# A change to a kernel

A Trainium2 kernel in raw Bass. Each change is traced through the code before it is run; then its result is given, and at the end why.

## The inputs

From the reference program:

~~~python
kernel_name = 'mk_cond_seq_d2_seqx_r8_f9d781'
~~~

The reference program's inputs, by name, type and shape:

~~~text
x: float32 [4, 256, 256]
pos_BxS: int32 [4, 256]
cond_2048: float32 [4, 256]
L0_cond_ln1_w: float32 [256]
L0_cond_ln1_tw: float32 [256, 256]
L0_cond_ln2_w: float32 [256]
L0_cond_ln2_tw: float32 [256, 256]
L0_cond_Wq: float32 [256, 256]
L0_cond_Wk: float32 [32, 256]
L0_cond_Wv: float32 [32, 256]
L0_cond_Wo: float32 [256, 256]
L0_cond_Wg: float32 [1024, 256]
L0_cond_Wu: float32 [1024, 256]
L0_cond_Wd: float32 [256, 1024]
L1_cond_W_ada: float32 [512, 256]
L1_cond_b_ada: float32 [512]
L1_cond_Wq: float32 [256, 256]
L1_cond_Wkd: float32 [64, 256]
L1_cond_Wku: float32 [64, 64]
L1_cond_Wvu: float32 [64, 64]
L1_cond_Wo: float32 [256, 256]
~~~

## The kernel

This version passes the check below. Parts that the changes do not touch are left out, as marked.

~~~python
from contextlib import ExitStack
import numpy as np
import concourse.bass as bass
from concourse import mybir
ALU = mybir.AluOpType
ACT = mybir.ActivationFunctionType
AX_X = mybir.AxisListType.X
F32 = mybir.dt.float32
F32R = mybir.dt.float32r
BF16 = mybir.dt.bfloat16
I32 = mybir.dt.int32
P = 128
B, S, C = 4, 256, 256
RING = 8
NT = B * S // P
HALVES = S // P
CF = C // P
# ... lines 18 to 35 left out
KCOL = [0, 128, 128 + 37]
# ... lines 37 to 71 left out
def context_rows(layer):
    heads = [((2 * side + slot) * (2, 4)[layer] + k * (1, 2)[layer]) for side in range(2) for k in range(2) for slot in range(2)]
    width = (D0, 2 * D1)[layer]
    return np.concatenate([np.arange(width) + h * (D0, D1)[layer] for h in heads])
def build_two_blocks(nc, d, out):
    with ExitStack() as ctx:
# ... lines 78 to 81 left out
        bank = [ctx.enter_context(nc.psum_tensor(f"bank{i}", [P, 512], F32)) for i in range(8)]
# ... lines 83 to 91 left out
        cond_t = sb("cond_t", [P, CF, B])
        ln_w = sb("ln_w", [P, 8])
# ... lines 94 to 102 left out
        s2 = sb("s2", [P, CF, B])
        s3 = sb("s3", [P, CF, B])
        shift3 = sb("shift3", [P, CF, B])
# ... lines 106 to 129 left out
        tw2 = early[:, CF * C:2 * CF * C].rearrange("p (f o) -> p f o", f=CF)
        w_ada = early[:, 2 * CF * C:4 * CF * C].rearrange("p (f o) -> p f o", f=CF)
# ... lines 132 to 168 left out
        ld_qkv = sem("ld_qkv"); ld_wo0 = sem("ld_wo0"); ld_mlp = [sem(f"ld_mlp{i}") for i in range(2)]
        ld_cond2 = sem("ld_cond2"); ld_l1 = sem("ld_l1"); ld_id = sem("ld_id"); stored = sem("stored")
        const_ready = sem("const_ready")
        split_w = sem("split_w")
        cond1_done = sem("cond1_done"); cond2_done = sem("cond2_done")
        s_ready = sem("s_ready")
# ... lines 175 to 177 left out
        hT_ready = sem("hT_ready"); qkv_done = sem("qkv_done"); v0_done = sem("v0_done")
        rope_mul = sem("rope_mul"); rope_add = sem("rope_add"); hi_done = sem("hi_done"); lo_done = sem("lo_done")
        qk_turned = sem("qk_turned"); qT_act = sem("qT_act"); qT_dve = sem("qT_dve"); kT_done = sem("kT_done")
# ... lines 181 to 189 left out
        c_done = sem("c_done"); cT_done = sem("cT_done"); kv_done = sem("kv_done"); v1_done = sem("v1_done"); kmul_done = sem("kmul_done")
        kadd_done = sem("kadd_done"); khi_done = sem("khi_done"); klo_done = sem("klo_done"); k1_turned = sem("k1_turned"); kT1_act = sem("kT1_act"); kT1_dve = sem("kT1_dve")
        q1_done = sem("q1_done"); q1mul = sem("q1mul"); q1add = sem("q1add"); q1hi = sem("q1hi"); q1lo = sem("q1lo")
        q1_turned = sem("q1_turned"); qT1_act = sem("qT1_act"); qT1_dve = sem("qT1_dve")
        k_ones = sem("k_ones"); v1_filled = sem("v1_filled"); sums_copied = sem("sums_copied"); tok_done = sem("tok_done")
# ... lines 195 to 200 left out
        def turn(layer, b):
            return layer * B + b
        def kT1_copied(n):
            b, c = divmod(n, 3)
            return (kT1_act, b + 1) if c == 1 else (kT1_dve, 2 * b + 1 + c // 2)
        def rows_moved(n):
            return 16 * (n // 2 + 1) if n < B else 16 * (B // 2 + 2 * ((n - B) // 2 + 1))
        BANK_S, BANK_ST, BANK_PV, BANK_CT, BANK_MISC = (0, 1), (2, 3), (4, 5), 6, 7
        SLOTS = B * ST_UNITS
        PV_LAG = 2
        AT_TURN_MAX, AT_COPY_MAX = 4 - ST_UNITS, 5 - ST_UNITS
        AT_SUMS, AT_TOK, AT_NORM = (7, 11), (8, 12), (9, 13)
        AT_TURN, AT_CTXT, AT_OUT, AT_RESIDUAL, AT_SQUARES, AT_SECOND = 14, 15, 16, 17, 18, 19
# ... lines 214 to 223 stand in the diff
        def _(sp):
            def load(dst, name, done, pat=None, **kw):
                src = d[name]
                sp.dma_start(dst, src.rearrange(pat, **kw) if pat else src).then_inc(done, 16)
            load(cond_t[:], "cond_t", ld_cond, "(f p) b -> p f b", p=P)
            load(ln_w[:], "ln_w", ld_cond)
            load(tw1, "tw1", ld_cond, "(f p) o -> p f o", p=P)
            load(hT[:], "x_t", ld_xt, "(f p) t -> p f t", p=P)
            load(w_qkv[:], "w_qkv", ld_qkv, "(f p) o -> p f o", p=P)
            load(w_o0[:], "w_o0", ld_wo0, "(f p) o -> p f o", p=P)
            load(tw2, "tw2", ld_cond2, "(f p) o -> p f o", p=P)
            load(w_ada, "w_ada", ld_cond2, "(f p) o -> p f o", p=P)
            load(rope_q1[:], "c_rope_q", ld_l1, "p h (a c) -> p h a c", a=3)
# ... lines 237 to 241 left out
            for layer in range(2):
                for b in range(B):
# ... lines 244 to 248 left out
                    for par in range(2):
                        at = 64 * par + 3 * D1
                        sp.dma_start(qT1[at:at + 2, b, :, :].bitcast(F32),
# ... lines 252 to 257 left out
        def _(pool):
            pool.memset(minus_half[:], -0.5).then_inc(const_ready, 1)
            pool.memset(v0[:, :, D0:2 * D0], 1.0).then_inc(const_ready, 1)
            pool.wait_ge(ld_id, 48)
            pool.tensor_scalar(ident_r[:], ident[:], 1.0, 1.0, ALU.mult, ALU.mult).then_inc(const_ready, 1)
            for i in range(2):
                pool.tensor_scalar(k_parts[:, i, 3 * D0:4 * D0].rearrange("p (a c) -> p a c", a=2),
                                   ones2[:, :].unsqueeze(1).broadcast_to([P, 2, D1]), 1.0, 1.0,
                                   ALU.mult, ALU.mult).then_inc(k_ones, 1)
            pool.wait_ge(const_ready, 2)
            pool.wait_ge(meansq_done, 1)
            pool.tensor_tensor(rstd[:, 0, :], meansq[:, 0, :], minus_half[:], ALU.pow).then_inc(rstd_done, 1)
            pool.tensor_scalar(ident_b[:], ident[:], 1.0, 1.0, ALU.mult, ALU.mult).then_inc(const_ready, 1)
            pool.tensor_scalar(mask_b[:], mask_f, 1.0, 1.0, ALU.mult, ALU.mult).then_inc(const_ready, 1)
            for t in range(NT):
                n = t % 2
                pool.wait_ge(rope_mul, t + 1)
# ... lines 275 to 277 left out
                pool.tensor_tensor(roped[:, n, :], rope_c[:, n, :], rope_s[:, n, :], ALU.add).then_inc(rope_add, 1)
# ... lines 279 to 285 left out
            def split_chunk(n):
# ... lines 287 to 289 left out
                pool.tensor_scalar(hi, src, 1.0, 1.0, ALU.mult, ALU.mult).then_inc(split_w, 1)
# ... lines 291 to 305 left out
            def around_v1(tiles):
                for tile in tiles:
                    pieces = tile[:, 0:4 * G1 * D1].rearrange("p (g a e) -> p g a e", g=G1, a=4)
                    pool.memset(pieces[:, :, 0:3:2, :], 0.0).then_inc(v1_filled, 1)
                    pool.memset(pieces[:, :, 3, :], 1.0).then_inc(v1_filled, 1)
                    pool.memset(tile[:, 4 * G1 * D1:], 0.0).then_inc(v1_filled, 1)
            def q1_sum(t):
                n = t % 2
                pool.wait_ge(q1mul, t + 1)
                if t >= 2:
                    pool.wait_ge(q1lo, t - 1)
                pool.tensor_tensor(roped[:, n, 0:C], rope_c[:, n, 0:C], rope_s[:, n, 0:C], ALU.add).then_inc(q1add, 1)
# ... lines 318 to 327 left out
            for i in range(2):
                pool.tensor_scalar(k1_parts[i][:, :, :, 3 * D1:4 * D1].rearrange("p m r e -> p (m r) e"),
                                   ones2[:, :].unsqueeze(1).broadcast_to([P, 2 * 3 * G1, D1]), 1.0, 1.0,
                                   ALU.mult, ALU.mult).then_inc(k_ones, 1)
# ... lines 332 to 344 left out
        def _(pe):
            def mm(o, l, r, start=True, stop=True):
                return pe.matmul(o, l, r, start=start, stop=stop, skip_group_check=True)
            pe.wait_ge(ld_cond, 48)
            for f in range(CF):
                for k in range(CF):
                    last = mm(bank[7][:, B * f:B * f + B], tw1[:, k, f * P:(f + 1) * P], cond_t[:, k, :], k == 0, k == CF - 1)
            last.then_inc(cond1_done, 1)
            def project0(t):
                n = t % 2
                pe.wait_ge(hT_ready, t // 2 + 1)
                if t >= 2:
                    pe.wait_ge(rope_mul, t - 1)
                    pe.wait_ge(v0_done, t - 1)
                for k in range(CF):
                    last = mm(bank[n][:, 0:QK0 + D0], hT[:, k, t * P:(t + 1) * P], w_qkv[:, k, :], k == 0, k == CF - 1)
                last.then_inc(qkv_done, 1)
            def turn0(t):
                n = t % 2
                pe.wait_ge(lo_done, t + 1)
                if t == 0:
                    pe.wait_ge(const_ready, 3)
                    pe.wait_ge(k_ones, 2)
                if t >= 2:
                    pe.wait_ge(qT_act, t - 1)
                    pe.wait_ge(qT_dve, t - 1)
                for h in range(H0):
                    parts = q0_parts[:, n, h].rearrange("p a c -> p (a c)")
                    last = mm(bank[2 + 2 * n + h // 4][0:3 * D0, (h % 4) * P:(h % 4 + 1) * P], parts, ident_r[:])
                    if h == 3:
                        last.then_inc(qk_turned, 1)
                last.then_inc(qk_turned, 1)
# ... lines 377 to 411 stand in the diff
                    half, pair = divmod(u, 4)
                    for j in range(2):
                        last = mm(o[:, j * S:(j + 1) * S], qT[0:3 * D0, b, 2 * pair + j, half * P:(half + 1) * P],
                                  kT[0:3 * D0, b * S:(b + 1) * S])
                else:
                    r = slice(64 * (u % 2), 64 * (u % 2) + 3 * D1)
                    if u < 4:
                        pair0, count, q0, kc, width, mc = 4 * (u // 2), 4, 0, 0, P, 0
                    else:
                        pair0, count, q0, kc, width, mc = 2 * ((u - 4) // 2), 2, P, KCOL[1], WIDE, P
                    og = o[:].rearrange("p (j c) -> p j c", j=count)[:, :, 0:width]
                    mm(og, ident_b[:], mask_b[:, mc:mc + width].unsqueeze(1).broadcast_to([P, count, width]), True, False)
                    for j in range(count):
                        last = mm(og[:, j, :], qT1[r, b, pair0 + j, q0:q0 + P], kT1[b][r, (pair0 + j) // 2, kc:kc + width], False, True)
                last.then_inc(s_done, 1)
            def turn_max(layer, b):
# ... lines 428 to 436 stand in the diff
                        pe.wait_ge(x1_done, layer * B + max(0, b - 2))
                for half in range(HALVES):
                    m = 2 * (H0, H1)[layer]
                    last = mm(bank[BANK_MISC][0:m, half * P:(half + 1) * P], max_parts[:, n % 2, half, 0:m], ident_r[:])
                last.then_inc(mt_done, 1)
            def scores_t(layer, b, i):
                unit = st_unit(layer, b, i)
# ... lines 444 to 449 stand in the diff
                if layer == 0:
                    pair, kh = 2 * side + slot, second
                    last = mm(o[:], kT[0:3 * D0 + 2, b * S + kh * P:b * S + (kh + 1) * P],
                              qT[0:3 * D0 + 2, b, 2 * pair:2 * pair + 2, :])
                else:
                    g, par = 2 * side + slot, second
                    r = slice(64 * par, 64 * par + 3 * D1 + 2)
                    og = o[:].rearrange("p (j q) -> p j q", j=2)
                    mm(og, ident_b[:], mask_b[:, P + WIDE:].unsqueeze(1).broadcast_to([P, 2, S]), True, False)
                    for (q0, q1), kc in zip(QUERIES, KCOL):
                        last = mm(og[:, :, q0:q1], kT1[b][r, g, kc:kc + P], qT1[r, b, 2 * g:2 * g + 2, q0:q1], False, True)
                last.then_inc(st_done, 1)
# ... lines 462 to 472 stand in the diff
                if layer == 0:
                    mm(o, v0[:, 2 * b + second, :], p.rearrange("p k s q -> p s k q"), second == 0, second == 1).then_inc(pv_done, 1)
                    return
                g = 2 * side + slot
                for c, (q0, q1) in enumerate(QUERIES):
                    half = q0 // P
                    last = mm(o[:, half, :, q0 % P:q1 - half * P], v1[b][c][:, (4 * g + 1 - second) * D1:(4 * g + 5 - second) * D1],
                              p[:, :, half, q0 % P:q1 - half * P], second == 0 and c == 0, second == 1)
                last.then_inc(pv_done, 1)
            def turn_sums(layer, b, side):
                n = 2 * turn(layer, b) + side
                pe.wait_ge(sums_copied, n + 1)
                if side:
# ... lines 486 to 491 stand in the diff
            def turn_ctx(layer, b):
                n = turn(layer, b)
                pe.wait_ge(ctx_done, 2 * n + 2)
                for side in range(2):
                    for half in range(HALVES):
                        last = pe.transpose(bank[BANK_CT][:, (2 * side + half) * P:(2 * side + half + 1) * P],
                                            ctxs[:, side, half * P:(half + 1) * P], ident[:])
                last.then_inc(ct_done, 1)
            def out_proj(layer, b):
                n = turn(layer, b)
                pe.wait_ge(ctxT_done, n + 1)
                pe.wait_ge(mt_copied, layer * B + min(b + 3, B))
                if n:
                    pe.wait_ge(x1_done, n)
                if layer == 0 and b == 0:
                    pe.wait_ge(ld_wo0, 16)
                w = w_o0 if layer == 0 else w_o1
                for half in range(HALVES):
# ... lines 510 to 519 stand in the diff
                        scores_t(layer, *divmod(slot, ST_UNITS))
                    for b, u in score_units(layer, slot):
                        scores(layer, b, u)
                    if slot % 2 == 1:
                        for unit in (slot - PV_LAG - 1, slot - PV_LAG):
                            if 0 <= unit < SLOTS:
                                pv(layer, *divmod(unit, ST_UNITS))
                    for b in due(slot, AT_TURN_MAX):
                        turn_max(layer, b)
                    for side in range(2):
                        for b in due(slot, AT_TOK[side]):
                            turn_sums(layer, b, side)
                    for b in due(slot, AT_TURN):
# ... lines 533 to 538 stand in the diff
                if t == 0:
                    pe.wait_ge(x1_done, B)
                if t >= 2:
                    pe.wait_ge(hlo_done, t - 1)
                for k in range(CF):
                    last = pe.transpose(bank[6 + t % 2][:, k * P:(k + 1) * P], xn[:, t % 2, k * P:(k + 1) * P], ident[:])
                last.then_inc(xnT_done, 1)
            def three(o, hi_l, lo_l, hi_r, lo_r, first, last):
                mm(o, hi_l, hi_r, first, False)
                mm(o, lo_l, hi_r, False, False)
                return mm(o, hi_l, lo_r, False, last)
            def gate_up(c, j):
                n = c * NI + j
# ... lines 552 to 584 left out
            def latent(c):
# ... lines 586 to 588 left out
                for k in range(CF):
                    last = mm(bank[(0, 6)[c]][0:LATENT, :], w_kd[:, k, :], hT[:, k, c * 512:(c + 1) * 512], k == 0, k == 1)
                last.then_inc(c_done, 1)
            def keys_values(b):
                pe.wait_ge(cT_done, 5 * (2 * (b // 2) + 2))
                if b:
                    pe.wait_ge(kmul_done, b)
                    pe.wait_ge(v1_done, b)
                else:
                    pe.wait_ge(silu_done, 2 * NI)
                for c in range(3):
                    last = mm(bank[1][:, c * P:(c + 1) * P], cT[:, b, c, :], w_kv)
                last.then_inc(kv_done, 1)
            def turn_k1(b, c):
# ... lines 603 to 609 left out
                for g in range(G1):
                    parts = k1_parts[b % 2][:, c * G1 + g].rearrange("p r e -> p (r e)")
                    last = mm(bank[2 + n % 2][:, g * P:(g + 1) * P], parts, ident_r[:])
                last.then_inc(k1_turned, 1)
            def project_q1(t):
# ... lines 615 to 621 left out
                if t >= 3:
                    pe.wait_ge(q1mul, t - 1)
                for k in range(CF):
                    last = mm(bank[BANK_Q1[t]][:, 0:C], hT[:, k, t * P:(t + 1) * P], w_q1[:, k, :], k == 0, k == 1)
                last.then_inc(q1_done, 1)
            def turn_q1(t):
# ... lines 628 to 630 left out
                for hb in range(2):
                    if t:
                        pe.wait_ge((qT1_act, qT1_dve)[hb], t)
                    for j in range(4):
                        pair = 4 * hb + j
                        parts = q1_parts[:, t % 2, 2 * pair:2 * pair + 2].rearrange("p h a c -> p (h a c)")
                        last = mm(bank[4 + hb][:, j * P:(j + 1) * P], parts, ident_r[:])
# ... lines 638 to 669 left out
            latent(1)
            turn_k1(1, 0)
            turn_k1(1, 1)
            keys_values(2)
            turn_k1(1, 2)
            for t in range(NT):
                if t + 2 < NT:
                    project_q1(t + 2)
                turn_q1(t)
                if t in (0, 2):
                    turn_k1(2 + t // 2, 0)
                    turn_k1(2 + t // 2, 1)
                if t in (1, 3):
# ... lines 683 to 688 stand in the diff
            act.dma_start(pos_i[:], d["pos"]).then_inc(ld_tab, 16)
            act.dma_start(inv_freq[:], d["c_inv_freq"]).then_inc(ld_tab, 16)
            act.dma_start(x[:], d["x"].rearrange("b (h p) f -> p (b h) f", p=P)).then_inc(ld_x, 16)
            act.dma_start(ident[:], d["c_ident"]).then_inc(ld_id, 16)
            act.dma_start(ones2[:], d["c_ones"]).then_inc(ld_id, 16)
            act.dma_start(mask_f, d["c_mask"]).then_inc(ld_id, 16)
            act.wait_ge(prep, PREP_ARG)
            act.activation(trig, arg, ACT.Sin).then_inc(trig_done, 1)
            act.wait_ge(ld_x, 16)
            for t in range(NT):
                if t:
                    act.wait_ge(sumsq_done, t)
                act.activation(squares, x[:, t, :], ACT.Square, accum_out=sumsq[:, 0, t:t + 1]).then_inc(sumsq_done, 1)
# ... lines 702 to 710 left out
            def value0(t):
                act.wait_ge(rope_mul, t + 1)
                if t == 0:
                    act.wait_ge(rstd_done, 1)
                act.activation(v0[:, t, 0:D0], bank[t % 2][:, QK0:QK0 + D0], ACT.Copy, scale=rstd[:, 0, t:t + 1]).then_inc(v0_done, 1)
            def qT0(t):
                act.wait_ge(qk_turned, 3 * t + 1)
                act.activation(qT[0:3 * D0, t // 2, 0:4, (t % 2) * P:(t % 2 + 1) * P],
                               bank[2 + 2 * (t % 2)][0:3 * D0, :].rearrange("p (h c) -> p h c", h=4), ACT.Copy).then_inc(qT_act, 1)
                act.wait_ge(qk_turned, 3 * t + 3)
                act.activation(kT[:, t * P:(t + 1) * P], bank[6][:, 0:P], ACT.Copy).then_inc(kT_done, 1)
# ... lines 722 to 729 left out
            def exp(layer, b, i):
                unit = st_unit(layer, b, i)
                act.wait_ge(st_done, unit + 1)
                if unit == 0:
                    act.wait_ge(const_ready, 5)
# ... lines 735 to 738 left out
            def copy_sums(layer, b, side):
                n = 2 * turn(layer, b) + side
                act.wait_ge(pv_done, st_unit(layer, b, 4 * side + 3) + 1)
                if n >= 2:
                    act.wait_ge(tok_done, n - 1)
                act.activation(sums_v[:, side, :], bank[BANK_PV[side]][:], ACT.Copy).then_inc(sums_copied, 1)
            def copy_ctxT(layer, b):
# ... lines 746 to 749 left out
                act.activation(ctxT[:].rearrange("p k q -> p (k q)"), bank[BANK_CT][:], ACT.Copy).then_inc(ctxT_done, 1)
# ... lines 751 to 755 left out
            def attention(layer):
                for slot in range(SLOTS + AT_SQUARES - ST_UNITS + 1):
                    if slot < SLOTS:
                        exp(layer, *divmod(slot, ST_UNITS))
                    for side in range(2):
                        for b in due(slot, AT_SUMS[side]):
                            copy_sums(layer, b, side)
                    for b in due(slot, AT_CTXT):
                        copy_ctxT(layer, b)
                    if layer == 0:
                        for b in due(slot, AT_SQUARES):
                            sumsq1(b)
            attention(0)
            def h_hi_part(t):
                act.wait_ge(xnT_done, t + 1)
                for k in range(CF):
                    last = act.activation(h_hi[:, k, t * P:(t + 1) * P], bank[6 + t % 2][:, k * P:(k + 1) * P], ACT.Copy,
                                          scale=s2[:, k, t // 2:t // 2 + 1])
# ... lines 774 to 784 left out
            act.wait_ge(s_ready, 8)
            for t in range(4):
                h_hi_part(t)
            for c in range(2):
                for j in range(NI):
                    silu_part(c, j)
                    if j or c:
                        act_hi_part(*divmod(c * NI + j - 1, NI))
# ... lines 793 to 795 left out
            def h1_part(t):
                act.wait_ge(lnT_done, t + 1)
                for k in range(CF):
                    act.activation(hT[:, k, t * P:(t + 1) * P], bank[6 + t % 2][:, k * P:(k + 1) * P], ACT.Identity,
                                   scale=s3[:, k, t // 2:t // 2 + 1], bias=shift3[:, k, t // 2:t // 2 + 1]).then_inc(h1_done, 1)
            def latent_copies(c):
# ... lines 802 to 804 left out
                for (tile, at, keys) in ((0, 0, slice(0, 128)), (1, 0, slice(0, 65, 64)), (1, 2, slice(96, 222)),
                                         (2, 0, slice(131, 256)), (2, 125, slice(0, 129, 64))):
                    width = len(range(keys.start, keys.stop, keys.step or 1))
                    act.activation(dst[:, :, tile, at:at + width], src[:, :, keys], ACT.Copy).then_inc(cT_done, 2)
            def values1(b):
# ... lines 810 to 814 left out
                last.then_inc(v1_done, 1)
# ... lines 816 to 831 left out
            def qT1_copy(t):
                act.wait_ge(q1_turned, 2 * t + 1)
                act.activation(qT1[:, t // 2, 0:4, (t % 2) * P:(t % 2 + 1) * P],
                               bank[4][:].rearrange("p (h c) -> p h c", h=4), ACT.Copy).then_inc(qT1_act, 1)
            def kT1_copy(b):
                act.wait_ge(k1_turned, 3 * b + 2)
                act.activation(kT1[b][:, :, KCOL[1]:KCOL[1] + P], bank[2 + (3 * b + 1) % 2][:].rearrange("p (g k) -> p g k", g=G1),
                               ACT.Copy).then_inc(kT1_act, 1)
# ... lines 840 to 868 left out
        def _(dve):
# ... lines 870 to 876 left out
            step(dve.tensor_tensor(ang, pos_f[:].unsqueeze(2).broadcast_to([P, NT, D0 // 2]),
                                   inv_freq[:].unsqueeze(1).broadcast_to([P, NT, D0 // 2]), ALU.mult))
            for i in range(2):
                step(dve.tensor_scalar(turns[:, i], ang, 1.0 / TWO_PI, 0.25 * i, ALU.mult, ALU.add))
            step(dve.tensor_scalar(turns, turns, ROUND, ROUND, ALU.add, ALU.subtract))
            for i in range(2):
                step(dve.scalar_tensor_tensor(arg[:, i], turns[:, i], -PI_C1, ang, ALU.mult, ALU.add))
            step(dve.scalar_tensor_tensor(arg, turns, -PI_C2, arg, ALU.mult, ALU.add))
            step(dve.scalar_tensor_tensor(arg, turns, -PI_C3, arg, ALU.mult, ALU.add))
            step(dve.tensor_scalar(arg[:, 1], arg[:, 1], float(np.pi / 2), None, ALU.add))
# ... lines 887 to 889 left out
            for f in range(CF):
                last = dve.tensor_scalar(s1[:, f, :], bank[7][:, B * f:B * f + B], 1.0, ln_w[:, f:f + 1], ALU.add, ALU.mult)
                last.then_inc(s_ready, 1)
            dve.wait_ge(s_ready, 2)
            dve.wait_ge(ld_xt, 16)
            for b in range(B):
                for f in range(CF):
                    last = dve.tensor_scalar(hT[:, f, b * S:(b + 1) * S], hT[:, f, b * S:(b + 1) * S], s1[:, f, b:b + 1], None, ALU.mult)
                last.then_inc(hT_ready, 1)
            dve.wait_ge(sumsq_done, NT)
            dve.tensor_scalar(meansq[:, 0, :], sumsq[:, 0, :], 1.0 / C, EPS0, ALU.mult, ALU.add).then_inc(meansq_done, 1)
# ... lines 901 to 903 left out
            dve.tensor_tensor(cos0[:], trig[:, 1], r, ALU.mult).then_inc(table_ready, 1)
            dve.tensor_tensor(sin0[:, :, 1, :], trig[:, 0], r, ALU.mult).then_inc(table_ready, 1)
            dve.scalar_tensor_tensor(sin0[:, :, 0, :], trig[:, 0], -1.0, r, ALU.mult, ALU.mult).then_inc(table_ready, 1)
            def rope0(t):
                n = t % 2
                dve.wait_ge(qkv_done, t + 1)
                if t == 0:
                    dve.wait_ge(table_ready, 3)
                if t >= 2:
                    dve.wait_ge(rope_add, t - 1)
                heads = bank[n][:, 0:QK0].rearrange("p (m c) -> p m c", c=D0 // 2)
                halves = bank[n][:, 0:QK0].rearrange("p (m a c) -> p m a c", a=2, c=D0 // 2)
                dve.tensor_tensor(rope_c[:, n, :].rearrange("p (m c) -> p m c", c=D0 // 2), heads,
                                  cos0[:, t, :].unsqueeze(1).broadcast_to([P, 2 * (H0 + 1), D0 // 2]), ALU.mult)
                dve.tensor_tensor(rope_s[:, n, :].rearrange("p (m a c) -> p m a c", a=2, c=D0 // 2), halves[:, :, ::-1, :],
                                  sin0[:, t, :, :].unsqueeze(1).broadcast_to([P, H0 + 1, 2, D0 // 2]), ALU.mult).then_inc(rope_mul, 1)
            def lo0(t):
                n = t % 2
                dve.wait_ge(hi_done, t + 1)
                q = q0_parts[:, n]
                dve.tensor_tensor(q[:, :, 1, :], roped[:, n, 0:H0 * D0].rearrange("p (h c) -> p h c", h=H0), q[:, :, 0, :], ALU.subtract)
                dve.tensor_tensor(k_parts[:, n, 2 * D0:3 * D0], roped[:, n, H0 * D0:QK0], k_parts[:, n, 0:D0], ALU.subtract).then_inc(lo_done, 1)
            def qkT0(t):
# ... lines 927 to 948 stand in the diff
                dve.wait_ge(s_done, unit + 1)
                o = bank[BANK_S[unit % 2]]
                if u == 0 and n >= 2:
                    dve.wait_ge(max_split, n - 1)
                if layer == 0:
                    half, pair = divmod(u, 4)
                    dst, src = neg_max[:, n % 2, half * H0 + 2 * pair:half * H0 + 2 * pair + 2], o[:].rearrange("p (j c) -> p j c", j=2)
                else:
                    pairs = neg_max[:, n % 2, :].rearrange("p (a n r) -> p a n r", a=HALVES, r=2)[:, :, :, u % 2]
                    if u < 4:
                        dst, src = pairs[:, 0, 4 * (u // 2):4 * (u // 2) + 4], o[:].rearrange("p (j c) -> p j c", j=4)
                    else:
                        v = (u - 4) // 2
                        dst, src = pairs[:, 1, 2 * v:2 * v + 2], o[:].rearrange("p (j c) -> p j c", j=2)[:, :, 0:WIDE]
                dve.tensor_reduce(dst, src, AX_X, ALU.max, negate=True).then_inc(max_done, 1)
# ... lines 964 to 985 left out
            def normalise(layer, b, side):
                n = 2 * turn(layer, b) + side
# ... lines 988 to 990 left out
                part = bank[BANK_CT][:].rearrange("p (g r e) -> p g r e", g=8, e=D1)
                r = recip[:, side, :].rearrange("p (g r) -> p g r", r=2)
                dst = ctxs[:, side, :].rearrange("p (g r e) -> p g r e", g=8, e=D1)
                if layer == 0:
                    r = r[:, :, 0:1]
                    src = part[:, :, 2:3, 0]
                else:
                    src = part[:, :, 2:4, 0]
                dve.reciprocal(r, src).then_inc(recip_done, 1)
                dve.wait_ge(recip_done, n + 1)
                if layer == 0:
                    dve.tensor_tensor(dst.rearrange("p g r e -> p g (r e)"), part[:, :, 0:2, :].rearrange("p g r e -> p g (r e)"),
                                      r.broadcast_to([P, 8, D0]), ALU.mult).then_inc(ctx_done, 1)
                else:
                    dve.tensor_tensor(dst, part[:, :, 0:2, :], r.unsqueeze(3).broadcast_to([P, 8, 2, D1]), ALU.mult).then_inc(ctx_done, 1)
            def residual(layer, b):
# ... lines 1007 to 1017 stand in the diff
                        row_max(layer, b, u)
                        if u == S_UNITS[layer] - 1:
                            split_max(layer, b)
                    for b in due(slot, AT_COPY_MAX):
                        copy_max(layer, b)
                    for side in range(2):
                        for b in due(slot, AT_NORM[side]):
                            normalise(layer, b, side)
                    for b in due(slot, AT_RESIDUAL):
                        residual(layer, b)
                    if layer == 0:
                        for b in due(slot, AT_SECOND):
                            second_norm(b)
# ... lines 1031 to 1036 stand in the diff
                if t >= 2:
                    dve.wait_ge(xnT_done, t - 1)
                dve.tensor_scalar(xn[:, t % 2, :], x[:, t, :], rstd[:, 1, t:t + 1], None, ALU.mult).then_inc(xn_done, 1)
            def h_lo_part(t):
                dve.wait_ge(hhi_done, t + 1)
                sl = slice(t * P, (t + 1) * P)
                for k in range(CF):
                    last = dve.scalar_tensor_tensor(h_lo[:, k, sl], bank[6 + t % 2][:, k * P:(k + 1) * P], s2[:, k, t // 2:t // 2 + 1],
                                                    h_hi[:, k, sl], ALU.mult, ALU.subtract)
                last.then_inc(hlo_done, 1)
            def product(c, j):
                n = c * NI + j
                dve.wait_ge(up_done, n + 1)
# ... lines 1050 to 1053 left out
                dve.tensor_tensor(prod[:, n % 2, :], bank[2 + n % 2][:], silu[:, n % 2, :], ALU.mult).then_inc(prod_done, 1)
# ... lines 1055 to 1059 left out
            def residual2(t):
                dve.wait_ge(down_done, t + 1)
                dve.tensor_tensor(x[:, t, :], bank[4 + t % 2][:, 0:C], x[:, t, :], ALU.add).then_inc(x2_done, 1)
            def layer_norm(t):
# ... lines 1064 to 1068 left out
                dve.tensor_scalar(meansq[:, 2, t:t + 1], mean_var[:, t, 1:2], EPS1, None, ALU.add).then_inc(meansq_done, 1)
            def scale_ln(t):
# ... lines 1071 to 1075 left out
                dve.tensor_scalar(xn[:, t % 2, :], x[:, t, :], mean_var[:, t, 0:1], rstd[:, 2, t:t + 1], ALU.subtract, ALU.mult).then_inc(ln_done, 1)
            dve.wait_ge(s_ready, 8)
# ... lines 1078 to 1098 left out
            def rope_k(b):
                dve.wait_ge(v1_done, b + 1)
# ... lines 1101 to 1103 left out
                for c in range(3):
                    kc = k[:, c, :]
                    dve.tensor_tensor(rope_kc[:, c, :].rearrange("p (m e) -> p m e", e=D1 // 2), kc.rearrange("p (m e) -> p m e", e=D1 // 2),
                                      rope_k1[:, c, 0:1, :].broadcast_to([P, 2 * G1, D1 // 2]), ALU.mult)
                    last = dve.tensor_tensor(rope_ks[:, c, :].rearrange("p (m a e) -> p m a e", a=2, e=D1 // 2),
                                             kc.rearrange("p (m a e) -> p m a e", a=2, e=D1 // 2)[:, :, ::-1, :],
                                             rope_k1[:, c, 1:3, :].unsqueeze(1).broadcast_to([P, G1, 2, D1 // 2]), ALU.mult)
                last.then_inc(kmul_done, 1)
                dve.wait_ge(kmul_done, b + 1)
# ... lines 1113 to 1115 left out
                dve.tensor_tensor(roped_k, rope_kc, rope_ks, ALU.add).then_inc(kadd_done, 1)
# ... lines 1117 to 1121 left out
            def kT1_copy(b, c):
                dve.wait_ge(k1_turned, 3 * b + c + 1)
                src = bank[2 + (3 * b + c) % 2][:].rearrange("p (g k) -> p g k", g=G1)
                at = KCOL[1] + P - KCOL[2] if c == 2 else 0
                dve.tensor_copy(kT1[b][:, :, KCOL[c] + at:KCOL[c] + P], src[:, :, at:P]).then_inc(kT1_dve, 1)
            def rope_q(t):
# ... lines 1128 to 1132 left out
                dve.tensor_tensor(rope_c[:, n, 0:C].rearrange("p (m c) -> p m c", c=D1 // 2), q.rearrange("p (m c) -> p m c", c=D1 // 2),
                                  rope_q1[:, n, 0:1, :].broadcast_to([P, 2 * H1, D1 // 2]), ALU.mult)
                dve.tensor_tensor(rope_s[:, n, 0:C].rearrange("p (m a c) -> p m a c", a=2, c=D1 // 2),
                                  q.rearrange("p (m a c) -> p m a c", a=2, c=D1 // 2)[:, :, ::-1, :],
                                  rope_q1[:, n, 1:3, :].unsqueeze(1).broadcast_to([P, H1, 2, D1 // 2]), ALU.mult).then_inc(q1mul, 1)
            def qT1_copy(t):
                dve.wait_ge(q1_turned, 2 * t + 2)
                dve.tensor_copy(qT1[:, t // 2, 4:8, (t % 2) * P:(t % 2 + 1) * P],
                                bank[5][:].rearrange("p (h c) -> p h c", h=4)).then_inc(qT1_dve, 1)
# ... lines 1142 to 1166 left out
            kT1_copy(1, 0)
            kT1_copy(1, 2)
            rope_k(2)
            k1_lo(2)
            for t in range(NT):
                if t + 2 < NT:
                    rope_q(t + 2)
                if t == 2:
                    k1_lo(3)
                qT1_copy(t)
                if t in (0, 2):
                    kT1_copy(2 + t // 2, 0)
                if t in (1, 3):
# ... lines 1180 to 1185 stand in the diff
    import numpy as _np
    import concourse.bacc as _bacc
    from concourse import mybir as _mybir
    from concourse.bass_utils import run_bass_kernel_spmd as _run
    a = {k: _np.asarray(v) for k, v in inputs.items()}
    l0 = lambda n: a["L0_cond_" + n]
    l1 = lambda n: a["L1_cond_" + n]
    col = lambda v: v.reshape(-1, P).T
    laid = {
        "x": a["x"],
        "x_t": a["x"].reshape(B * S, C).T,
        "pos": a["pos_BxS"].reshape(NT, P).T,
        "cond_t": a["cond_2048"].T,
        "ln_w": _np.concatenate([col(l0("ln1_w")), col(l0("ln2_w")), col(l1("b_ada"))], axis=1),
        "tw1": l0("ln1_tw").T, "tw2": l0("ln2_tw").T, "w_ada": l1("W_ada").T,
# ... lines 1201 to 1209 left out
    for name, v in laid.items():
# ... lines 1211 to 1217 left out
~~~

## The check

Each version is built for the chip and then run in the instruction-level simulator with its race detector on. The run must end, and the outputs must be finite and agree with the reference within bounds. A version can fail by a data race, a semaphore race, a deadlock, NaN or inf, wrong values, a read of memory that it has not written, or a refusal by the build. The simulator fills memory that was never written with NaN and refuses most reads of bytes that still belong to an earlier tile. The race detector takes semaphore waits and drains, with what follows from them, as order. Queue order serves between TensorE's matmuls and transposes, except in the row-tile case below; on another engine it does not order a compute instruction's write after an earlier compute instruction's read, whatever the distance. It also counts as data races, when nothing orders them, two engines on one PSUM bank and 32-partition quadrant, reads included; two matmuls from different row tiles of one tiling mode into one bank and quadrant; and two Pool instructions in which different Q7 cores both read or both write the same 16 partitions, the cores being counted from each operand's start partition. A wait on an engine's compute instruction covers its earlier compute instructions. Most reads of SBUF or PSUM bytes last written under another tensor's name are refused, padding included.

## Change 1, to the kernel above

~~~diff
--- before.py
+++ after.py
@@ -214,10 +214,14 @@
         def due(slot, offset):
             b, rest = divmod(slot - offset, ST_UNITS)
             return [b] if rest == 0 and 0 <= b < B else []
+        EARLY = ({6: 3, 7: 3}, {3: 2, 4: 2, 5: 3, 6: 3, 7: 2})
+        def early_units(layer, t):
+            first = sum(n for at, n in EARLY[layer].items() if at < t)
+            return range(first, first + EARLY[layer].get(t, 0))
         def score_units(layer, slot):
             per = S_UNITS[layer]
             upto = lambda n: min(B * per, (n + 1 + 12) * per // ST_UNITS) if n >= -1 else 0
-            return [divmod(g, per) for g in range(upto(slot - 1) if slot >= 0 else 0, upto(slot))]
+            return [divmod(g, per) for g in range(upto(slot - 1) if slot >= 0 else sum(EARLY[layer].values()), upto(slot))]
         BANK_Q1 = (0, 7, 6, 7, 6, 7, 6, 7)
         block = ctx.enter_context(nc.Block())
         @block.sync
@@ -377,35 +381,26 @@
                 if t:
                     pe.wait_ge(kT_done, t)
                 mm(bank[6][:, 0:P], k_parts[:, n, :], ident_r[:]).then_inc(qk_turned, 1)
-            pe.wait_ge(ld_qkv, 16)
-            project0(0)
-            project0(1)
-            pe.wait_ge(ld_cond2, 32)
-            pe.wait_ge(s_ready, 2)
-            for i, w in enumerate([(tw2, 0), (tw2, 1), (w_ada, 0), (w_ada, 1), (w_ada, 2), (w_ada, 3)]):
-                at = B * (CF + i)
-                for k in range(CF):
-                    last = mm(bank[7][:, at:at + B], w[0][:, k, w[1] * P:(w[1] + 1) * P], cond_t[:, k, :], k == 0, k == CF - 1)
-            last.then_inc(cond2_done, 1)
-            for t in range(NT):
-                if t + 2 < NT:
-                    project0(t + 2)
-                turn0(t)
             def scores(layer, b, u):
                 unit = s_unit(layer, b, u)
                 o = bank[BANK_S[unit % 2]]
-                if layer == 0 and b == 0 and u == 0:
-                    pe.wait_ge(qT_act, NT)
-                    pe.wait_ge(qT_dve, NT)
-                    pe.wait_ge(kT_done, NT)
-                if layer == 1 and b == 0 and u == 0:
-                    pe.wait_ge(qT1_act, NT)
-                    pe.wait_ge(qT1_dve, NT)
-                    pe.wait_ge(kT1_act, B)
-                    pe.wait_ge(kT1_dve, 2 * B)
-                    pe.wait_ge(v1_done, B)
-                    pe.wait_ge(const_ready, 5)
-                    pe.wait_ge(v1_filled, 3 * 3 * B)
+                if u == 0 and layer == 0:
+                    pe.wait_ge(qT_act, 2 * b + 2)
+                    pe.wait_ge(qT_dve, 2 * b + 2)
+                    pe.wait_ge(kT_done, 2 * b + 2)
+                    if b == 0:
+                        pe.wait_ge(rope_mul, NT)
+                        pe.wait_ge(v0_done, NT)
+                if u == 0 and layer == 1:
+                    pe.wait_ge(qT1_act, 2 * b + 2)
+                    pe.wait_ge(qT1_dve, 2 * b + 2)
+                    pe.wait_ge(kT1_act, b + 1)
+                    pe.wait_ge(kT1_dve, 2 * b + 2)
+                    if b == 0:
+                        pe.wait_ge(const_ready, 5)
+                        pe.wait_ge(q1mul, 1)
+                        pe.wait_ge(v1_done, B)
+                        pe.wait_ge(kmul_done, B)
                 if unit >= 2 and not (layer == 1 and b == 0 and u < 2):
                     pe.wait_ge(max_done, unit - 1)
                 if layer == 0:
@@ -428,9 +423,10 @@
                 n = turn(layer, b)
                 pe.wait_ge(max_split, n + 1)
                 if layer == 0 and b == 0:
-                    pe.wait_ge(s_ready, 8)
+                    pe.wait_ge(s_ready, 2)
                 elif b == 0:
                     pe.wait_ge(x1_done, B)
+                    pe.wait_ge(q1mul, NT)
                 else:
                     pe.wait_ge(mt_copied, n)
                     if n - 2 > 0:
@@ -444,6 +440,14 @@
                 o = bank[BANK_ST[unit % 2]]
                 if i == 0:
                     pe.wait_ge(m_rows[b % 2], rows_moved(turn(layer, b)))
+                    if b == 0:
+                        pe.wait_ge((qT_act, qT1_act)[layer], NT)
+                        pe.wait_ge((qT_dve, qT1_dve)[layer], NT)
+                        if layer == 0:
+                            pe.wait_ge(kT_done, NT)
+                        else:
+                            pe.wait_ge(kT1_act, B)
+                            pe.wait_ge(kT1_dve, 2 * B)
                 if unit >= 2 and not (layer == 1 and b == 0 and i < 2):
                     pe.wait_ge(exp_done, unit - 1)
                 side, second, slot = i // 4, i // 2 % 2, i % 2
@@ -462,11 +466,11 @@
             def pv(layer, b, i):
                 n = turn(layer, b)
                 side, second, slot = i // 4, i // 2 % 2, i % 2
+                if i == 0 and layer == 1 and b == 0:
+                    pe.wait_ge(v1_filled, 3 * 3 * B)
                 if i % 4 == 0:
                     if n:
                         pe.wait_ge(sums_copied, 2 * (n - 1) + side + 1)
-                    if layer == 0 and b == 0 and side == 0:
-                        pe.wait_ge(v0_done, NT)
                 pe.wait_ge(exp_done, st_unit(layer, b, i) + 1)
                 o = bank[BANK_PV[side]][64 * slot:64 * slot + 64, :].rearrange("p (s k q) -> p s k q", s=HALVES, k=2)
                 p = probs[:, st_unit(layer, b, i) % RING, :].rearrange("p (k s q) -> p k s q", k=2, s=HALVES)
@@ -486,6 +490,8 @@
                     pe.wait_ge(ctx_done, n)
                 elif n:
                     pe.wait_ge(ctxT_done, n // 2)
+                else:
+                    pe.wait_ge(s_ready, 8)
                 for i in range(4):
                     last = pe.transpose(bank[BANK_CT][:, i * P:(i + 1) * P], sums_v[:, side, i * P:(i + 1) * P], ident[:])
                 last.then_inc(tok_done, 1)
@@ -510,10 +516,19 @@
                     for k in range(2):
                         last = mm(bank[BANK_MISC][:, half * C:(half + 1) * C], ctxT[:, k, half * P:(half + 1) * P], w[:, k, :], k == 0, k == 1)
                 last.then_inc(wo_done, 1)
+            def cond2():
+                pe.wait_ge(ld_cond2, 32)
+                pe.wait_ge(kT_done, NT)
+                for i, w in enumerate([(tw2, 0), (tw2, 1), (w_ada, 0), (w_ada, 1), (w_ada, 2), (w_ada, 3)]):
+                    for k in range(CF):
+                        last = mm(bank[BANK_CT][:, B * i:B * i + B], w[0][:, k, w[1] * P:(w[1] + 1) * P], cond_t[:, k, :], k == 0, k == CF - 1)
+                last.then_inc(cond2_done, 1)
             def attention(layer):
                 for b, u in score_units(layer, -1):
                     if (b, u) == (1, 0):
                         turn_max(layer, 0)
+                        if layer == 0:
+                            cond2()
                     scores(layer, b, u)
                 for slot in range(SLOTS + AT_OUT - ST_UNITS + 1):
                     if slot < SLOTS:
@@ -533,6 +548,15 @@
                         turn_ctx(layer, b)
                     for b in due(slot, AT_OUT):
                         out_proj(layer, b)
+            pe.wait_ge(ld_qkv, 16)
+            project0(0)
+            project0(1)
+            for t in range(NT):
+                if t + 2 < NT:
+                    project0(t + 2)
+                turn0(t)
+                for u in early_units(0, t):
+                    scores(0, 0, u)
             attention(0)
             def turn_xn(t):
                 pe.wait_ge(xn_done, t + 1)
@@ -683,6 +707,8 @@
                     turn_k1(2 + t // 2, 2)
                 if t == 1:
                     keys_values(3)
+                for u in early_units(1, t):
+                    scores(1, 0, u)
             attention(1)
         @block.scalar
         def _(act):
@@ -927,22 +953,6 @@
                 dve.wait_ge(qk_turned, 3 * t + 2)
                 dve.tensor_copy(qT[0:3 * D0, t // 2, 4:8, (t % 2) * P:(t % 2 + 1) * P],
                                 bank[3 + 2 * (t % 2)][0:3 * D0, :].rearrange("p (h c) -> p h c", h=4)).then_inc(qT_dve, 1)
-            rope0(0)
-            rope0(1)
-            for t in range(NT):
-                lo0(t)
-                if t >= 1:
-                    qkT0(t - 1)
-                if t + 2 < NT:
-                    rope0(t + 2)
-                if t == 0:
-                    dve.wait_ge(cond2_done, 1)
-                    for f in range(CF):
-                        cond = lambda i: bank[7][:, B * (CF + i):B * (CF + i) + B]
-                        dve.tensor_scalar(s2[:, f, :], cond(f), 1.0, ln_w[:, CF + f:CF + f + 1], ALU.add, ALU.mult).then_inc(s_ready, 1)
-                        dve.tensor_scalar(s3[:, f, :], cond(CF + f), ln_w[:, 2 * CF + f:2 * CF + f + 1], 1.0, ALU.add, ALU.add).then_inc(s_ready, 1)
-                        dve.tensor_scalar(shift3[:, f, :], cond(2 * CF + f), ln_w[:, 3 * CF + f:3 * CF + f + 1], None, ALU.add).then_inc(s_ready, 1)
-            qkT0(NT - 1)
             def row_max(layer, b, u):
                 unit = s_unit(layer, b, u)
                 n = turn(layer, b)
@@ -1007,11 +1017,20 @@
                 dve.wait_ge(wo_done, turn(layer, b) + 1)
                 xb = x[:, 2 * b:2 * b + 2, :]
                 dve.tensor_tensor(xb, bank[BANK_MISC][:].rearrange("p (h c) -> p h c", h=2), xb, ALU.add).then_inc(x1_done, 1)
+            def cond_vectors():
+                dve.wait_ge(cond2_done, 1)
+                for f in range(CF):
+                    cond = lambda i: bank[BANK_CT][:, B * i:B * i + B]
+                    dve.tensor_scalar(s2[:, f, :], cond(f), 1.0, ln_w[:, CF + f:CF + f + 1], ALU.add, ALU.mult).then_inc(s_ready, 1)
+                    dve.tensor_scalar(s3[:, f, :], cond(CF + f), ln_w[:, 2 * CF + f:2 * CF + f + 1], 1.0, ALU.add, ALU.add).then_inc(s_ready, 1)
+                    dve.tensor_scalar(shift3[:, f, :], cond(2 * CF + f), ln_w[:, 3 * CF + f:3 * CF + f + 1], None, ALU.add).then_inc(s_ready, 1)
             def attention(layer):
                 for b, u in score_units(layer, -1):
                     if (b, u) == (1, 0):
                         split_max(layer, 0)
                         copy_max(layer, 0)
+                        if layer == 0:
+                            cond_vectors()
                     row_max(layer, b, u)
                 for slot in range(SLOTS + AT_SECOND - ST_UNITS + 1):
                     for b, u in score_units(layer, slot):
@@ -1031,6 +1050,17 @@
             def second_norm(b):
                 dve.wait_ge(sumsq_done, NT + 2 * b + 2)
                 dve.tensor_scalar(meansq[:, 1, 2 * b:2 * b + 2], sumsq[:, 1, 2 * b:2 * b + 2], 1.0 / C, EPS0, ALU.mult, ALU.add).then_inc(meansq_done, 1)
+            rope0(0)
+            rope0(1)
+            for t in range(NT):
+                lo0(t)
+                if t >= 1:
+                    qkT0(t - 1)
+                if t + 2 < NT:
+                    rope0(t + 2)
+                for u in early_units(0, t):
+                    row_max(0, 0, u)
+            qkT0(NT - 1)
             attention(0)
             def scale_xn(t):
                 dve.wait_ge(rstd_done, 1 + t // 2 + 1)
@@ -1180,6 +1210,8 @@
                     kT1_copy(2 + t // 2, 2)
                 if t == 1:
                     rope_k(3)
+                for u in early_units(1, t):
+                    row_max(1, 0, u)
             attention(1)
 PREP_ARG = 11
 def kernel(**inputs):
~~~

### Trace

1. Hunks in order.
 - `EARLY`, `early_units`, and a new start in `score_units` for slot -1.
 - PE: the projection loop and the cond2 matmuls leave their old place; `scores` gets per-batch waits (banks 0, 1).
 - `turn_max`: `s_ready` 8 becomes 2, and layer 1 adds `q1mul` NT (bank 7).
 - `scores_t`: gains the q/k copy waits (banks 2, 3).
 - `pv`: gains `v1_filled`, loses `v0_done`.
 - `turn_sums`: gains `s_ready` 8 (bank 6).
 - `cond2()` now writes bank 6, columns 0 to 23, and is called at (1,0) of layer 0.
 - PE loops issue early scores.
 - DVE mirrors this: `cond_vectors`, and early `row_max` in both layers.

2. Unit counts. `half, pair = divmod(u, 4)` gives 8 units in layer 0. In layer 1, u 0 to 3 cover half 0 and u 4 to 11 half 1, so 12. With `ST_UNITS` 8, `upto(-1)` is 12 in layer 0 and 18 in layer 1. Early totals are 6 and 12. Layer 0: t=6 gives range(0,3), t=7 gives range(3,6), and the attention prologue gives 6 to 11. Layer 1: t=3 {0,1}, t=4 {2,3}, t=5 {4,5,6}, t=6 {7,8,9}, t=7 {10,11}; the prologue gives 12 to 17, which is (1,0) to (1,5). No unit is skipped or repeated, and (1,0) still occurs in both prologues, so `turn_max`, `split_max` and `copy_max` still run for b=0. Slot 0 starts at `upto(-1)`, unchanged.

3. Layer 0, banks 0 and 1. `project0(6)` fills bank 0 and `project0(7)` bank 1, issued at PE t=4 and t=5. Their readers are `rope0` on DVE and `value0` on ACT. Could early unit 0 overwrite unread projections? `pe.wait_ge(rope_mul, NT)` and `pe.wait_ge(v0_done, NT)` stand before unit 0, and unit 1 follows on the same queue. Both banks are free.

4. Layer 0 operands. Batch 0 reads `qT[..., 0, ...]` and `kT[.., 0:256]`, which are tiles 0 and 1. `qT_act`, `qT_dve` and `kT_done` ≥ 2 cover exactly those. Batch b waits 2b+2; batch 3 waits 8. Copies of later tiles go to other columns.

5. Does the layer 0 interleave deadlock? DVE at t=5 ends with `rope0(7)`; at t=6 it runs `lo0(6)`, `qkT0(5)`, then row_max 0 to 2. PE at t=6 runs `turn0(6)`, needing `lo_done` 7 and `qT_dve` 5 (`qkT0(4)`, DVE t=5), both ahead of the row_max. Scores 0 to 2 then need `rope_mul` 8 (already issued) and, for unit 2, `max_done` 1. At t=7, `turn0(7)` needs `lo_done` 8 and `qT_dve` 6, ahead of row_max 3 to 5. `qkT0(7)` comes last, needing only `turn0(7)`. The ACT loop is left out; `v0_done` 8 would stick only if `value0(7)` stood behind something needing these scores, such as `qT0(7)`. Nothing printed suggests it, so no cycle appears on the printed lines.

6. Bank 7 in layer 0. cond1 writes columns 0 to 7; its DVE readers increment `s_ready` to 2. `turn_max(0,0)` now waits only for 2. Is another bank 7 reader pending? The old readers of columns 8 and up were the cond2 vectors, now in bank 6. So 2 suffices.

7. Bank 6 in layer 0. Before `cond2` the writer is the key matmul of `turn0`, the reader `kT` on ACT. `pe.wait_ge(kT_done, NT)` orders the last read. DVE reads `bank[BANK_CT][:, B * i:B * i + B]` after `cond2_done` 1; i runs 0 to 5 and the readers use `f`, `CF+f`, `2*CF+f`, so the layout agrees. The next writer is `turn_sums` with n=0, behind `s_ready` 8 = 2+6, all DVE increments. Each group of four columns finishes its k loop before the next start clears the bank's bits; the Trainium skill's PSUM page says clearing leaves data alone. Closed.

8. Does `cond2` cycle with DVE? PE: `turn_max`, `cond2`, scores(1,0). DVE: `split_max`, `copy_max`, `cond_vectors`, `row_max(1,0)`. Same order; `cond2` needs only the load and ACT's key copies, and the latter precede `exp`. Its operands `tw2` and `w_ada` sit in `early`, and they are now read later. If another tile reuses `early`, that is in left-out lines; a guard on `cond2_done` or `s_ready` still holds. Later consumers of s2, s3 and shift3 wait `s_ready` 8 in print on ACT and DVE.

9. Removed waits, layer 0. Banks 2 to 5 were freed by the NT waits in `scores`; now `scores_t` at b=0, i=0 waits `qT_act`, `qT_dve` and `kT_done` NT, ahead of the first bank 2 write, and `pv` in banks 4, 5 follows on PE. `v0_done` NT moved earlier on the same queue. Closed for those banks.

10. Layer 1, banks 0 and 1. Unit 32 goes to bank 0, unit 33 to bank 1. Bank 0 last held `project_q1(0)` (`BANK_Q1[0]` = 0; later tiles use 7 and 6), read by `rope_q(0)`: `q1mul` 1. Bank 1 last held `keys_values(3)`, issued at t=1, read by values on ACT and `rope_k(3)`: `v1_done` 4 and `kmul_done` 4. u<2 skips the max wait, and these waits replace it. Unit 34 waits `max_done` 33, which is unit 32's max.

11. Layer 1 progress. At PE t=3: `project_q1(5)` needs `q1mul` 4 (`rope_q(3)`, DVE t=1). `kmul_done` 4 comes from `rope_k(3)` at DVE t=1. Scores 0, 1 are issued; DVE t=3 runs `rope_q(5)`, `qT1_copy(3)`, the k copy, then row_max 0, 1. At t=5, `project_q1(7)` needs `q1mul` 6, which is `rope_q(5)` at DVE t=3. DVE's `rope_q(7)` at t=5 needs `q1_done` 8, issued before that trip's scores. Unit 36 waits `max_done` 35, the max of u=2 at t=4. At t=7 no projection remains and u=10, 11 finish. No circular wait.

12. Layer 1 operands. Batch 0 needs `qT1` tiles 0, 1 (counts 2), kT1[0] (`kT1_act` 1, `kT1_dve` 2), and `ident_b`, `mask_b` through `const_ready` 5. DVE's key copies go b by b, (b,0) then (b,2), so 2b+2 identifies both.

13. Hidden overlap: `qT1_copy` writes all 128 rows, including rows 48 and up where the SP DMA later places the max. Could that DMA now precede a copy? It targets one batch b; its data derives from batch b's scores, which waited for both of b's copies. Batch 1 waits 4. Ordered.

14. Banks 6 and 7 in layer 1. `turn_max(1,0)` waits `q1mul` NT, covering `project_q1(6)` and `project_q1(7)` reads. Banks 2 to 5 are covered by the layer 1 waits in `scores_t`. `v1_filled` 36 precedes the first `pv` read of v1. `neg_max` slot 0 for n=4 waits `max_split` 3.

15. Names: `row_max` and `scores` are defined before the relocated loops; `early_units` sits in the enclosing scope. Operand forms are unchanged, only banks and columns differ.

16. Weighing: every lost wait reappears ahead of the access it protects. The riskiest access is the early unit 0/1 write to banks 0 and 1, closed by `rope_mul`/`v0_done` NT in layer 0 and `q1mul`/`v1_done`/`kmul_done` in layer 1. What remains is the unseen ACT order and the reuse of `early`. The forecast is a pass.

Verdict before the run: it passes the check (chance of passing: 83 in 100).

### Result

The version passed the check.

## Why change 1 passed

A near version deadlocked:

~~~text
DeadlockException: Deadlock detected!
simulate(): machine quiescent with 23 timeline(s) still parked — deadlock:
  core 0 I-171: parked on SemWait { wait: SyncWait { sync_type: semaphore, id: 118, ant_name: Some("meansq_done"), wait_mode: sem_ge_imm, wait_value: Some(2), wait_reg: None }, receive_overhead_ns: 35 }
  core 0 I-2282: parked on SemWait { wait: SyncWait { sync_type: semaphore, id: 142, ant_name: Some("st_done"), wait_mode: sem_ge_imm, wait_value: Some(1), wait_reg: None }, receive_overhead_ns: 4 }
[cut]
~~~

From that version to this one:

~~~diff
--- before.py
+++ after.py
@@ -1061,4 +1061,5 @@
                 for u in early_units(0, t):
                     row_max(0, 0, u)
+            qkT0(NT - 1)
             attention(0)
             def scale_xn(t):
~~~

The change moves the DVE rope loop down beside `attention(0)`. In that loop `qkT0(t - 1)` runs one tile late, so it makes only seven of the eight `qT_dve` increments. The call `qkT0(NT - 1)` after the loop makes the eighth.

The printed prologue hides a missing eighth. `scores` asks for `2 * b + 2`, that is 2 for batch 0 and 4 for batch 1. The first wait for all eight is the new one in `scores_t`, `pe.wait_ge((qT_act, qT1_act)[layer], NT)` with its `qT_dve` partner.

The near version lacks only that call. `qT_dve` then stays at 7, PE stops inside the first `scores_t`, before its matmul, and `st_done` never reaches 1. The message shows exactly that wait parked. The parked `meansq_done` wait for 2 is likely Pool waiting for `second_norm`, which needs finished attention. The PE wait itself is not in the visible part of the message. The rule comes from the code: a wait needs its full count of increments.

Elsewhere the removed waits reappear before the accesses they guard. Early scores overwrite banks 0 and 1 only after `pe.wait_ge(rope_mul, NT)` and `pe.wait_ge(v0_done, NT)`, or in layer 1 after `q1mul`, `v1_done` and `kmul_done`.

The trace in hindsight. The forecast was right. Steps 5 and 9 decide it together: step 5 places `qkT0(7)` last and finds it depends only on `turn0(7)`, and step 9 finds the NT waits in `scores_t` that need it. The trace did not join the two into the deadlock that the near version shows. Steps 3, 6, 7, 9, 10 and 14 close the bank reuse, and step 11 the layer 1 order.



Step 5 rested on the left-out ACT loop, and step 8 on left-out lines for reuse of `early`. The pass settles both in the simulator for this schedule. It says nothing about the chip.

To carry over. When a software-pipelined loop is moved and its consumers' waits are split per batch, count the producer's increments, trailing call included, against the largest wait that remains. The first partial waits can pass while the full one hangs.
